# A change to a kernel

A Trainium2 kernel in raw Bass. Each change is traced through the code before it is run; then its result is given, and at the end why.

## The inputs

From the reference program:

~~~python
kernel_name = 'mk_conv_preact_d2_conv_nhwc768_r2_3e757d'
~~~

The reference program's inputs, by name, type and shape:

~~~text
x: float32 [4, 32, 32, 384]
L0_conv_in_proj_w: float32 [384, 384]
L0_conv_conv_w: float32 [192, 1, 3, 3]
L0_conv_conv_b: float32 [192]
L0_conv_x_proj_w: float32 [4, 56, 192]
L0_conv_dt_projs_w: float32 [4, 192, 24]
L0_conv_dt_projs_b: float32 [4, 192]
L0_conv_A_logs: float32 [768, 16]
L0_conv_Ds: float32 [768]
L0_conv_out_norm_g: float32 [192]
L0_conv_out_norm_b: float32 [192]
L0_conv_out_proj_w: float32 [384, 192]
L1_conv_router_w: float32 [4, 384]
L1_conv_router_b: float32 [4]
L1_conv_fc1_w: float32 [4, 96, 384]
L1_conv_fc1_b: float32 [4, 96]
L1_conv_fc2_w: float32 [4, 384, 96]
L1_conv_fc2_b: float32 [4, 384]
~~~

## The kernel

This version passes the check below. Parts that the changes do not touch are left out, as marked.

~~~python
from contextlib import ExitStack
import concourse.bass as bass
from concourse import mybir
F32 = mybir.dt.float32
BF16 = mybir.dt.bfloat16
ALU = mybir.AluOpType
ACT = mybir.ActivationFunctionType
AX_X = mybir.AxisListType.X
P = 128
BATCH = 4
HW = 32
L = HW * HW
# ... lines 13 to 15 left out
DI = 192
HALF = DI - P
# ... lines 18 to 37 left out
BLK = 8
# ... lines 39 to 43 left out
CARRIES = {(2, 11): 0, (2, 12): 1, (2, 14): 2, (2, 15): 3, (3, 8): 4, (3, 11): 5}
ROUND_AT = (7, 10, 13)
ROUNDS = 3
AHEAD = 2
LN2 = 0.693147
LOG_MAX = 80.0
Y_STORED = 16 * 3
LAST_U = UNITS - 1
KINDS = (2, 0, 1)
XD = ((0, 2, 1, 3), (0, 1, 2, 3))
def need(eng, semaphore, value):
    if isinstance(value, int) and value <= 0:
        return
    eng.wait_ge(semaphore, value)
def neighbours(chunk):
    assert C // GN_GROUPS <= P
    return [c for c in range(NC) if abs(c - chunk) <= 1]
def halves():
    return [slice(q * BANK, (q + 1) * BANK) for q in range(L // BANK)]
def unit_of(u):
    return u // 4, u // 2 % 2, u % 2
def chunks_of(u):
    order = [("Z", ch) for ch in range(4)] + [("BT", 0)]
    if u % 2 == 0:
        order += [("UT", ch) for ch in range(4)]
    return order + [("DUP", i) for i in range(2 * CG)]
CHUNK = {}
for _u in range(UNITS):
    for _what in chunks_of(_u):
        CHUNK[(_u, *_what)] = len(CHUNK)
def chunk_slot(what, i):
    return {"Z": (0, 1, 2, 3), "BT": (4,), "UT": (5, 7, 10, 13), "DUP": (15, 16, 17, 18, 19, 20)}[what][i]
def u_load(b, what):
    return 3 * b + ("flat", "turned", "skip").index(what)
def by_block(t):
    return t.rearrange("p (j k) -> p k j", k=BLK)
def turned_from(t):
    return t.rearrange("p (j k w) -> p k w j", k=BLK, w=HW)
def turned_to(t):
    return t.rearrange("p (k w j) -> p k w j", k=BLK, w=HW)
def load_rows(sp, d, keep, shared, u):
    b, o, s = unit_of(u)
    rows = keep["rows"]
    sp.dma_start(rows[0:R], d["xd"][b, o, s * PR:s * PR + R]).then_inc(shared["rows_in"], 16)
    sp.dma_start(rows[PR:PR + N], d["xd"][b, o, 2 * PR + s * N:2 * PR + (s + 1) * N]).then_inc(shared["rows_in"], 16)
def load_u(sp, d, keep, shared, b, what):
    part = slice(b % 2 * HALF, (b % 2 + 1) * HALF)
    src = d["u"][b // 2] if what == "skip" else d["ub"][b // 2, ("flat", "turned").index(what)]
    sp.dma_start(keep["u01"][:], src[b % 2]).then_inc(shared["u_in"], 16)
    for lh in range(2):
        dst, rest = keep["u2"][lh * HALF:(lh + 1) * HALF], src[2, part]
        if what == "skip":
            sp.dma_start(dst, rest[:, halves()[lh]]).then_inc(shared["u_in"], 16)
        else:
            sp.dma_start(dst.rearrange("c (k j) -> c k j", k=BLK),
                         rest.rearrange("c (k r j) -> c k r j", k=BLK, r=2)[:, :, lh]).then_inc(shared["u_in"], 16)
def round_cols(r):
    return slice(r * BANK, (r + 1) * BANK)
def tokens(t, blk):
    return t[:, blk * P:(blk + 1) * P]
class Units:
    def __init__(self, nc, ctx, keep, ys, shared):
        def sb(name, shape, dt=F32):
            return ctx.enter_context(nc.sbuf_tensor("m_" + name, shape, dt))
        def sem(name):
            return ctx.enter_context(nc.semaphore("m_" + name))
        self.nc, self.keep, self.shared = nc, keep, shared
        flat = {k: ys[k][:].rearrange("p a l -> p (a l)") for k in ("y0", "y1")}
        self.zs, self.ez = flat["y0"][:, 0:ROUNDS * BANK], flat["y0"][:, ROUNDS * BANK:]
        self.dt_of = self.zs.rearrange("p (k c) -> p k c", k=BLK)
        self.lnz = flat["y1"][:, 0:ROUNDS * BANK]
        self.dup = (ys["y1"], sb("dup", [P, CG, L]))
        self.wz = flat["y1"][:, ROUNDS * BANK:]
        self.ut = sb("ut", [P, BLK, DI])
        self.dtut = sb("dtut", [P, 2, BLK, DI])
        self.bt = sb("bt", [P, 2, N, BLK])
        self.amin = sb("amin", [P, UNITS // BATCH * STEPS])
        self.aneg = sb("aneg", [P, UNITS // BATCH * STEPS])
        self.dsum = sb("dsum", [P, 2])
        self.dd = keep["area"][:].rearrange("p a l -> p (a l)").rearrange("p (n k j) -> p n k j", n=N, k=BLK)
        self.pm = ctx.enter_context(nc.psum_tensor("m_pm", [P, BANK], F32))
        self.chunk_done = sem("chunk_done")
        self.chunk_taken = sem("chunk_taken")
        self.amin_ready = sem("amin_ready")
        self.aexp_ready = sem("aexp_ready")
        self.aneg_ready = sem("aneg_ready")
        self.dsum_ready = sem("dsum_ready")
        self.abs_ready = sem("abs_ready")
        self.exp_ready = sem("exp_ready")
        self.w_ready = sem("w_ready")
        self.ln_ready = sem("ln_ready")
        self.short_ready = sem("short_ready")
        self.log_ready = sem("log_ready")
        self.floor_ready = sem("floor_ready")
        self.dt_ready = sem("dt_ready")
        self.dtu_ready = sem("dtu_ready")
        self.d_even = sem("d_even")
        self.d_odd = sem("d_odd")
        self.b_row = sem("b_row")
    def build_d(self, eng, tt, u, piece):
        eng.wait_ge(self.chunk_taken, CHUNK[u, "BT", 0] + 1)
        need(eng, self.b_row, STEPS * (u - 1) + 6 * (piece + 1) if u else 0)
        rows_n = slice(4 * piece, 4 * piece + 4)
        shape = [P, 4 * BLK, HALF]
        tt(self.dd[:, rows_n].rearrange("p n k j -> p (n k) j"),
           self.bt[:, u % 2, rows_n].rearrange("p n k -> p (n k)").unsqueeze(2).broadcast_to(shape),
           self.keep["mask"][:].unsqueeze(1).broadcast_to(shape), ALU.mult).then_inc(self.d_odd if piece % 2 else self.d_even, 1)
    def chunk(self, pe, u, what, i):
        b, o, s = unit_of(u)
        pm, rows, u01, u2, eye = self.pm, self.keep["rows"], self.keep["u01"], self.keep["u2"], self.keep["eye"]
        need(pe, self.chunk_taken, CHUNK[u, what, i])
        if what == "Z":
            pe.wait_ge(self.shared["rows_in"], 16 * 2 * (u + 1))
            for x in range(2):
                mm = pe.matmul(pm[:, x * DI:(x + 1) * DI], tokens(rows[0:R + 1], 2 * i + x), self.keep["wdt"][:, o + 2 * s],
                               start=True, stop=True)
        if what == "BT":
            for blk in range(BLK):
                mm = pe.transpose(pm[:, blk * N:(blk + 1) * N], tokens(rows[PR:PR + N], blk), eye[PR:PR + N, PR:PR + N])
        if what == "UT":
# ... lines 164 to 184 stand in the diff
        act.wait_ge(self.chunk_done, CHUNK[u, what, i] + 1)
        if what == "Z":
            need(act, self.dtu_ready, u)
            need(act, self.dt_ready, ROUNDS * u)
            dst, src = self.zs[:, 2 * DI * i:2 * DI * (i + 1)], pm[:, 0:2 * DI]
        if what == "BT":
            need(act, self.d_even, 2 * (u - 1))
            need(act, self.d_odd, 2 * (u - 1))
            dst = self.bt[:, u % 2].rearrange("p n k -> p k n")
            src = pm[:, 0:BLK * N].rearrange("p (k n) -> p k n", k=BLK)
        if what == "UT":
            need(act, self.dtu_ready, u)
            dst, src = self.ut[:, 2 * i:2 * i + 2], pm[:, 0:2 * DI].rearrange("p (x c) -> p x c", x=2)
        if what == "DUP":
            dst, src = self.dup[u % 2][:, i // 2, halves()[i % 2]], pm[:]
        if what == "Z" and u:
            nc.scalar.copy(dst, src)
            nc.scalar.activation(self.ez[:, 2 * DI * i:2 * DI * (i + 1)], src, ACT.Abs).then_inc(self.chunk_taken, 1)
        else:
            nc.scalar.copy(dst, src).then_inc(self.chunk_taken, 1)
    def exponent(self, act, u, part):
        nc, zs, ez = self.nc, self.zs, self.ez
        if part == 0:
            act.wait_ge(self.chunk_taken, CHUNK[u, "Z", 3] + 1)
            nc.scalar.activation(ez, zs, ACT.Abs).then_inc(self.abs_ready, 1)
        if part == 1:
            if u:
                act.wait_ge(self.chunk_taken, CHUNK[u, "Z", 3] + 1)
            else:
                act.wait_ge(self.abs_ready, 1)
            nc.scalar.activation(ez, ez, ACT.Exp, scale=-1.0).then_inc(self.exp_ready, 1)
        if part == 2:
            act.wait_ge(self.exp_ready, u + 1)
            nc.scalar.activation(self.wz, ez, ACT.Identity, bias=1.0).then_inc(self.w_ready, 1)
    def build_rows(self, act, u, piece, lo, hi):
        if lo == 0:
            act.wait_ge(self.chunk_taken, CHUNK[u, "BT", 0] + 1)
            need(act, self.b_row, STEPS * (u - 1) + 6 * (piece + 1) if u else 0)
        for at in range(lo, min(hi, 4 * BLK)):
            n, blk = 4 * piece + at // BLK, at % BLK
            row = self.nc.scalar.activation(self.dd[:, n, blk], self.keep["mask"][:], ACT.Identity,
                                            scale=self.bt[:, u % 2, n, blk:blk + 1])
        if hi >= 4 * BLK:
            row.then_inc(self.d_even, 1)
    def times_u(self, dve, u):
        dve.wait_ge(self.dt_ready, ROUNDS * (u + 1))
        dve.wait_ge(self.chunk_taken, CHUNK[u - u % 2, "UT", 3] + 1)
        need(dve, self.b_row, STEPS * (u - 1))
        self.nc.vector.tensor_tensor(self.dtut[:, u % 2].rearrange("p k c -> p (k c)"), self.zs, self.ut[:].rearrange("p k c -> p (k c)"),
                                     ALU.mult).then_inc(self.dtu_ready, 1)
class Norm:
    def __init__(self, nc, ctx, keep, ys):
        def sb(name, shape):
            return ctx.enter_context(nc.sbuf_tensor("n_" + name, shape, F32))
        def sem(name):
            return ctx.enter_context(nc.semaphore("n_" + name))
        self.nc, self.keep, self.ys = nc, keep, ys
        self.yt, self.sz = (ys[k][:].rearrange("p a l -> p (a l)").rearrange("p (t b c) -> p t b c", b=2, c=DI) for k in ("y1", "y0"))
        self.rest = keep["u01"][:].rearrange("p (t c) -> p t c", c=P)
        self.st = sb("st", [P, TT, 2, 6])
        self.mv = sb("mv", [P, TT, 2, 2])
        self.scale = sb("scale", [P, TT, 2])
        self.shift = sb("shift", [P, TT, 2])
        self.eps = sb("eps", [P, 1])
        self.y_in, self.sz_in = sem("y_in"), sem("sz_in")
        self.yt_done = sem("yt_done")
        self.yt_taken = sem("yt_taken")
        self.eps_ready = sem("eps_ready")
        self.stat_ready = sem("stat_ready")
        self.std_ready = sem("std_ready")
        self.shift_ready = sem("shift_ready")
        self.normal = sem("normal")
        self.gate_ready = sem("gate_ready")
        self.chain = sem("chain")
        self.links = 0
    def link(self, dve, ins):
        self.links += 1
        ins.then_inc(self.chain, 1)
        dve.wait_ge(self.chain, self.links)
    def turn(self, pe, ps, t):
        for kind in range(KIND):
            mm = pe.transpose(ps[:, kind * P:(kind + 1) * P], self.ys["y0"][:, kind, t * P:(t + 1) * P], self.keep["eye"][:])
        mm.then_inc(self.yt_done, 1)
    def take(self, act, ps, pair, t):
        act.wait_ge(self.yt_done, pair * TT + t + 1)
        self.nc.scalar.copy(self.yt[:, t, :, 0:P], ps[:, 0:2 * P].rearrange("p (b c) -> p b c", b=2))
        return self.nc.scalar.copy(self.yt[:, t, :, P:DI], ps[:, 2 * P:3 * P].rearrange("p (b c) -> p b c", b=2))
# ... lines 272 to 296 left out
    def gate(self, dve, pair, half):
        ts = slice(half * TT // 2, (half + 1) * TT // 2)
        whole = self.yt[:, ts].rearrange("p t b c -> p (t b) c")
        shape = [P, TT, DI]
# ... lines 301 to 305 left out
        tt(self.rest[:, ts].rearrange("p t (b c) -> p t b c", b=2), self.yt[:, ts, :, P:DI], self.sz[:, ts, :, P:DI], ALU.mult)
# ... lines 307 to 309 left out
def head(nc, d, keep, keep_from, ys, m, shared):
    with ExitStack() as ctx:
        def sb(name, shape, dt=F32):
            return ctx.enter_context(nc.sbuf_tensor("h_" + name, shape, dt))
        def sem(name):
            return ctx.enter_context(nc.semaphore("h_" + name))
        eye, gavg = keep["eye"], keep["gavg"]
# ... lines 317 to 327 left out
        zt = sb("zt", [P, TT, 2 * DI])
# ... lines 329 to 340 left out
        weights_in = {name: sem(f"{name}_in") for name in ("eye", "gavg", "win", "conv_p", "wx")}
# ... lines 342 to 379 left out
        def _(sp):
# ... lines 381 to 397 left out
            weights(eye=eye)
# ... lines 399 to 441 left out
        def _(pe):
            pe.wait_ge(weights_in["eye"], 16)
# ... lines 444 to 448 left out
            def transposes(b):
                pe.wait_ge(x_in[b], 16)
                for c in range(NC):
                    buf = big_for("T", b, c)
                    for t in range(TT):
                        mm = pe.transpose(buf[:, t * P:(t + 1) * P], xin[b % 2][:, t, c * P:(c + 1) * P], eye[:])
# ... lines 455 to 474 left out
            def in_proj_x(pair, kinds):
                pe.wait_ge(xn_ready, 2 * (pair + 1))
                pe.wait_ge(weights_in["win"], 16)
                for kind in kinds:
                    buf = big_for("X", pair, kind)
                    for q in halves():
# ... lines 481 to 483 left out
                        else:
                            for b in range(2):
                                for c in range(NC):
                                    mm = pe.matmul(buf[b * HALF:(b + 1) * HALF, q], win[:, c, P:DI], xn[b][:, c, q],
                                                   start=(c == 0), stop=(c == NC - 1))
                    mm.then_inc(xh_done, 1)
            def in_proj_z(pair, tiles):
                for t in tiles:
                    i = pair * TT + t
                    need(pe, z_ready, i - 1)
                    for b in range(2):
                        for c in range(NC):
                            mm = pe.matmul(pz[i % 2][:, b * DI:(b + 1) * DI], xn[b][:, c, t * P:(t + 1) * P], win[:, c, DI:C],
                                           start=(c == 0), stop=(c == NC - 1))
                    mm.then_inc(z_done, 1)
            def x_proj(pair, ats):
                pe.wait_ge(weights_in["wx"], 16)
                bufs = [big_for("P", pair, at) for at in ats]
                for q in halves():
# ... lines 503 to 506 left out
                    for at, buf in zip(ats, bufs):
                        o, b = XD[pair][at] // 2, XD[pair][at] % 2
                        rest_rows = slice(b * HALF, (b + 1) * HALF)
# ... lines 510 to 557 left out
        def _(act):
# ... lines 559 to 575 left out
            def silu_z(pair, tiles):
                for t in tiles:
# ... lines 578 to 580 left out
                    nc.scalar.activation(zt[:, t], pz[i % 2][:, 0:2 * DI], ACT.Silu).then_inc(z_ready, 1)
            def silu_conv(pair, kind):
# ... lines 583 to 590 left out
                nc.scalar.activation(xb[0].rearrange("p (k j) -> p k j", k=BLK), by_block(acc[:, kind]),
# ... lines 592 to 594 left out
            def take_xd(pair, at):
# ... lines 596 to 603 left out
                else:
                    nc.scalar.copy(dst[0:3 * PR].rearrange("p (k j) -> p k j", k=BLK), by_block(src[0:3 * PR]))
# ... lines 606 to 634 left out
            for part in range(3):
                m.exponent(act, 0, part)
# ... lines 637 to 666 left out
            m.build_rows(act, 0, 2, 0, 2 * BLK)
# ... lines 668 to 754 left out
def scan(nc, d, keep, ys, m, norm, shared):
    with ExitStack() as ctx:
        def sb(name, shape, dt=F32):
            return ctx.enter_context(nc.sbuf_tensor("s_" + name, shape, dt))
        def sem(name):
            return ctx.enter_context(nc.semaphore("s_" + name))
        eye, u01, u2 = (keep[k] for k in ("eye", "u01", "u2"))
        m.wz = sb("wz", [P, ROUNDS * BANK])[:]
        zs, ez, wz, pm, dd, dtut = m.zs, m.ez, m.wz, m.pm, m.dd, m.dtut
# ... lines 764 to 769 left out
        py = ctx.enter_context(nc.psum_tensor("s_py", [P, L], F32))
# ... lines 771 to 786 left out
        def flow(s):
            return slice(None, None, -1) if s else slice(None)
# ... lines 789 to 791 left out
        def _(sp):
            def load_crow(n):
# ... lines 794 to 796 left out
                for par in range(2):
                    row = d["xd"][b, o, 3 * PR + s * N + 2 * (n % NP) + par]
                    sp.dma_start(crow[par * HALF:(par + 1) * HALF, n % CROWS], row.partition_broadcast(HALF))\
                      .then_inc(crow_in[n % CROWS], 16)
            def store_y(b):
                sp.wait_ge(y_taken, 2 * (taken(b, 1) + 1))
                part = slice(b % 2 * HALF, (b % 2 + 1) * HALF)
                sp.dma_start(d["y"][b // 2, b % 2], y01[:]).then_inc(y_stored[b // 2], 16)
                rows = d["y"][b // 2, 2, part].rearrange("c (h x w) -> x c h w", x=2, w=HW // 2)
                for x in range(2):
                    sp.dma_start(rows[x], y2[x * HALF:(x + 1) * HALF].rearrange("c (h w) -> c h w", w=HW // 2))\
# ... lines 808 to 837 left out
        def _(pe):
            def spread_b(u, i):
# ... lines 840 to 847 left out
                for blk in range(BLK):
                    for r in range(2):
                        here = slice(r * HALF, (r + 1) * HALF)
                        for par in range(2):
                            mm = pe.matmul(pb[par * HALF:(par + 1) * HALF, step % 2, r * BANK + blk:(r + 1) * BANK:BLK],
                                           dtut[here, u % 2, blk, g * HALF:(g + 1) * HALF], dd[here, 2 * n + par, blk],
                                           start=True, stop=True)
                mm.then_inc(b_row, 1)
            def carry(b, piece, made):
                pe.wait_ge(y_added, made)
                if piece < 4:
                    q, w = halves()[piece // 2], piece % 2
                    mm = pe.matmul(py[:, q].rearrange("p (w h) -> p w h", h=HW)[:, w * HW // 4:(w + 1) * HW // 4], eye[:],
                                   y01[:].rearrange("p (h w) -> p w h", w=HW)[:, piece * HW // 4:(piece + 1) * HW // 4],
                                   start=False, stop=False)
                else:
                    for x in range(2):
                        lh = x ^ (piece - 4)
                        here, cols = slice(lh * HALF, (lh + 1) * HALF), slice(x * HW // 2, (x + 1) * HW // 2)
                        mm = pe.matmul(py2[x * HALF:(x + 1) * HALF].rearrange("p (w h) -> p w h", h=HW)[:, :, lh * HW // 2:(lh + 1) * HW // 2],
                                       eye[here, here], y2[here].rearrange("p (h w) -> p w h", w=HW)[:, cols], start=False, stop=False)
                mm.then_inc(y_carried, 1)
                pe.wait_ge(y_carried, len(CARRIES) * b + piece + 1)
            def add_y(n, part):
                b, o, s = unit_of(n // NP)
                first, last = n % (2 * NP) == 0, n % (2 * NP) == 2 * NP - 1
                if first and part == 0:
                    need(pe, y_taken, 2 * taken(b, o))
                at = n % TRIPLES * CG
                pe.wait_ge(hc_ready, 2 * n + (1 if part == 0 else 2))
                need(pe, y_added, CG * n + part)
                for r in range(2):
                    here = slice(r * HALF, (r + 1) * HALF)
                    into = (part + r) % CG
                    opens, closes = first and part == (0, 0, 1)[into], last and part == (2, 1, 2)[into]
                    for x in range(2):
                        if into < 2:
                            dst, src = py[x * HALF:(x + 1) * HALF, halves()[into]], h[here, at + x, halves()[into]]
                        else:
                            dst, src = py2[x * HALF:(x + 1) * HALF], h[here, at + 2, halves()[x]]
                        mm = pe.matmul(dst, eye[here, here], src, start=opens, stop=closes)
# ... lines 889 to 892 left out
            for u in range(UNITS):
                for i in range(STEPS):
# ... lines 895 to 905 left out
                    elif 6 <= i < 6 + TT:
# ... lines 907 to 911 left out
                        norm.turn(pe, pm, t)
# ... lines 913 to 915 left out
        def _(act):
            def logarithm(u, r):
# ... lines 918 to 920 left out
                nc.scalar.activation(pm[:], ez[:, round_cols(r)], ACT.Ln, bias=1.0).then_inc(ln_ready, 1)
            def share(k):
                return 4 * BLK * k // 12
# ... lines 924 to 940 left out
            for u in range(UNITS):
                b, o, s = unit_of(u)
                for i in range(STEPS):
# ... lines 944 to 962 left out
                    if u == LAST_U and 6 <= i < 6 + TT:
                        norm.take(act, pm, 0, i - 6).then_inc(norm.yt_taken, 1)
# ... lines 965 to 968 left out
        def _(dve):
            def softplus(u, r, part):
                at = round_cols(r)
                count = ROUNDS * u + r + 1
                if part == 0:
                    dve.wait_ge(w_ready, u + 1)
                    dve.wait_ge(ln_ready, count)
                    nc.vector.scalar_tensor_tensor(pm[:], wz[:, at], -1.0, pm[:], ALU.add, ALU.subtract).then_inc(short_ready, 1)
                if part == 1:
                    dve.wait_ge(short_ready, count)
                    nc.vector.tensor_tensor(pm[:], ez[:, at], pm[:], ALU.subtract).then_inc(log_ready, 1)
                if part == 2:
                    dve.wait_ge(log_ready, count)
                    nc.vector.scalar_tensor_tensor(pm[:], ez[:, at], LN2, pm[:], ALU.mult, ALU.max).then_inc(floor_ready, 1)
                if part == 3:
                    dve.wait_ge(floor_ready, count)
                    nc.vector.scalar_tensor_tensor(zs[:, at], zs[:, at], 0.0, pm[:], ALU.max, ALU.add).then_inc(dt_ready, 1)
            def take_y(b):
# ... lines 987 to 990 left out
                nc.vector.scalar_tensor_tensor(y01[:], u01[:], dsum[:, 0:1], py[:], ALU.mult, ALU.add).then_inc(y_taken, 1)
                nc.vector.scalar_tensor_tensor(y2[:], u2[:], dsum[:, 1:2], py2[:], ALU.mult, ALU.add).then_inc(y_taken, 1)
# ... lines 993 to 1026 left out
        def _(pool):
            def times_c(n, groups):
# ... lines 1029 to 1031 left out
                here = h[:, at + groups.start:at + groups.stop]
                nc.gpsimd.tensor_tensor(here, here, c.unsqueeze(1).broadcast_to([P, groups.stop - groups.start, L]),
# ... lines 1034 to 1042 left out
def tail(nc, d, keep, ys, norm, shared):
    with ExitStack() as ctx:
        def sb(name, shape, dt=F32):
            return ctx.enter_context(nc.sbuf_tensor("t_" + name, shape, dt))
        def sem(name):
            return ctx.enter_context(nc.semaphore("t_" + name))
        eye, gavg, wout, gam, bet, wr, rb, b1, b2, spread, eyeb = (
            keep[k] for k in ("eye", "gavg", "wout", "gam", "bet", "wr", "rb", "b1", "b2", "spread", "eyeb"))
# ... lines 1051 to 1140 left out
        sums = [s for s in order if s[0] in ("STA", "STB", "LG")]
# ... lines 1142 to 1144 left out
        def together(b):
            return slice(b, BATCH) if b >= 2 else slice(b, b + 1)
# ... lines 1147 to 1158 left out
        def _(sp):
            def load_xt(b, dst, chunks):
                sp.dma_start(dst, d["xt"][b, chunks].rearrange("c p l -> p c l")).then_inc(xt_in[b], 16)
            load_xt(0, area[:, 0:NC], slice(0, NC))
            load_xt(1, area[:, NC:2 * NC], slice(0, NC))
            load_xt(3, area[:, 2 * NC:BLK], slice(0, 2))
            load_xt(3, xt3[:].unsqueeze(1), slice(2, NC))
# ... lines 1166 to 1171 left out
            load_xt(2, area[:, 0:NC], slice(0, NC))
# ... lines 1173 to 1182 left out
        def _(pe):
# ... lines 1184 to 1186 left out
            def gated_back(pair, kind, half):
                pe.wait_ge(norm.gate_ready, 2 * pair + half + 1)
                for t in range(half * TT // 2, (half + 1) * TT // 2):
                    mm = pe.transpose(big_of("BK", pair, kind)[:, t * P:(t + 1) * P], norm.gated(t, kind), eye[:])
# ... lines 1191 to 1194 left out
            def project_rest(b, c, q):
                r = slice(b % 2 * HALF, (b % 2 + 1) * HALF)
# ... lines 1197 to 1234 left out
            def logits(b):
                pe.wait_ge(small_taken, little.index(("LR", b)) + 1)
                need(pe, lg_ready, b)
                for j in range(TURN):
                    mm = pe.transpose(stat[:, LOGITS + j * P:LOGITS + (j + 1) * P], lrow[:, j * P:(j + 1) * P], eye[:])
# ... lines 1240 to 1258 left out
            def second_layer(b, t):
# ... lines 1260 to 1263 left out
                tok = slice(t * P, (t + 1) * P)
# ... lines 1265 to 1268 left out
                for c in range(NC):
                    mm = pe.matmul(ps[:, c * P:(c + 1) * P], x1[:, b, c, tok], eye[:], start=False, stop=(c == NC - 1),
# ... lines 1271 to 1478 left out
def kept(nc, ctx, d):
    def sb(name, shape, dt=F32):
        return ctx.enter_context(nc.sbuf_tensor("k_" + name, shape, dt))
    keep = dict(
        eye=sb("eye", [P, P]), eyeb=sb("eyeb", [P, P], BF16), gavg=sb("gavg", [P, NC * NC, P]),
        wout=sb("wout", [P, 2, C]),
        gam=sb("gam", [P, DI]), bet=sb("bet", [P, DI]), wr=sb("wr", [P, NC, PR]), rb=sb("rb", [P, EXPERTS]),
# ... lines 1486 to 1488 left out
    keep["area"] = sb("area", [P, BLK, L])
    keep["rows"] = sb("rows", [2 * PR, L])
    keep["ones"] = keep["rows"][R:R + 1]
    keep["u01"] = sb("u01", [P, L])
    keep["u2"] = sb("u2", [P, BANK])
    keep["wdt"] = sb("wdt", [R + 1, DIRS, DI])
    keep["apar"] = sb("apar", [P, DIRS * STEPS])
    keep["dpar"] = sb("dpar", [P, 2, DIRS])
    keep["mask"] = sb("mask", [P, HALF])
# ... lines 1498 to 1501 left out
def bass_vision_mamba_moe(nc, x, eye, win, wx, gavg, conv_p, ones, wdt, apar, dpar, mask, wout, ln_g, ln_b, wr, rb, w1, b1, w2, b2, spread, eyeb, out):
    def scratch(name, shape, dt=F32):
        return nc.dram_tensor("scratch_" + name, shape, dt, kind="Internal").ap()
    d = dict(
        x=x.rearrange("b h w c -> b (h w) c"), eye=eye, win=win, wx=wx, gavg=gavg, conv_p=conv_p, ones=ones, wdt=wdt,
        apar=apar, dpar=dpar, mask=mask, wout=wout, ln_g=ln_g, ln_b=ln_b, wr=wr, rb=rb, w1=w1, b1=b1, w2=w2, b2=b2, spread=spread, eyeb=eyeb,
        out=out.rearrange("b h w c -> b (h w) c"),
        xt=scratch("xt", (BATCH, NC, P, L)), sz=scratch("sz", (PAIRS, P, TT, 2 * DI)),
# ... lines 1510 to 1513 left out
        def sem(name):
            return ctx.enter_context(nc.semaphore(name))
# ... lines 1516 to 1529 left out
def lay_out(np, a):
# ... lines 1531 to 1533 left out
    o["eye"] = np.eye(P, dtype=f)
# ... lines 1535 to 1541 left out
    for r in range(2):
        w = xw[2 * r:2 * r + 2]
        for at, part in ((r * PR, slice(0, R)), (2 * PR + r * N, slice(R, R + N)), (3 * PR + r * N, slice(R + N, R + 2 * N))):
            cols = slice(at, at + part.stop - part.start)
            wx[:, 0, :, cols] = w[:, 0:P, part]
            wx[:, 1, 0:HALF, cols] = wx[:, 1, HALF:P, cols] = w[:, P:, part]
# ... lines 1548 to 1551 left out
    cp = np.concatenate([by_kind(a["L0_conv_conv_w"].reshape(DI, 9).T), by_kind(a["L0_conv_conv_b"][None])], -1)
    o["conv_p"] = np.ascontiguousarray(cp.transpose(1, 0, 2))
    wdt = np.zeros((R + 1, DIRS, DI), f)
# ... lines 1555 to 1557 left out
    logs = a["L0_conv_A_logs"].reshape(DIRS, CG, HALF, NP, 2)
    o["apar"] = np.ascontiguousarray(logs.transpose(4, 2, 0, 1, 3).reshape(P, DIRS * STEPS))
    skips = a["L0_conv_Ds"].reshape(DIRS, DI)
    o["dpar"] = np.ascontiguousarray(by_kind(skips)[[0, 2]].transpose(1, 0, 2))
    o["mask"] = np.concatenate([np.eye(HALF, dtype=f)] * 2)
# ... lines 1563 to 1578 left out
    o["eyeb"] = o["eye"].astype(np.dtype("bfloat16"))
    return o
_INS = ["x", "eye", "win", "wx", "gavg", "conv_p", "ones", "wdt", "apar", "dpar", "mask", "wout", "ln_g", "ln_b", "wr", "rb", "w1", "b1", "w2",
# ... lines 1582 to 1600 left out
~~~

## The check

Each version is built for the chip and then run in the instruction-level simulator with its race detector on. The run must end, and the outputs must be finite and agree with the reference within bounds. A version can fail by a data race, a semaphore race, a deadlock, NaN or inf, wrong values, a read of memory that it has not written, or a refusal by the build. The simulator fills memory that was never written with NaN and refuses most reads of bytes that still belong to an earlier tile. The race detector takes semaphore waits and drains, with what follows from them, as order. Queue order serves between TensorE's matmuls and transposes, except in the row-tile case below; on another engine it does not order a compute instruction's write after an earlier compute instruction's read, whatever the distance. It also counts as data races, when nothing orders them, two engines on one PSUM bank and 32-partition quadrant, reads included; two matmuls from different row tiles of one tiling mode into one bank and quadrant; and two Pool instructions in which different Q7 cores both read or both write the same 16 partitions, the cores being counted from each operand's start partition. A wait on an engine's compute instruction covers its earlier compute instructions. Most reads of SBUF or PSUM bytes last written under another tensor's name are refused, padding included.

## Change 1, to the kernel above

~~~diff
--- before.py
+++ after.py
@@ -164,21 +164,25 @@
             if u and i:
                 need(pe, self.dt_ready, ROUNDS * u + i - 1)
             pe.wait_ge(self.shared["u_in"], 16 * 3 * (u_load(b, ("flat", "turned")[o]) + 1))
-            for lh in range(2):
-                part = slice(lh * HALF, (lh + 1) * HALF)
-                for x in range(2):
-                    blk = 2 * i + x
-                    pe.matmul(pm[part, x * DI + P:(x + 1) * DI], u2[part, blk * HALF:(blk + 1) * HALF], eye[part, part],
-                              start=True, stop=True)
-                mm = pe.transpose(pm[:, lh * DI:lh * DI + P], tokens(u01[:], 2 * i + lh), eye[:])
+            for x in range(2):
+                blk = 2 * i + x
+                for toks in range(2):
+                    out = slice(toks * HALF, (toks + 1) * HALF)
+                    pe.matmul(pm[out, x * DI + P:(x + 1) * DI], u2[out, blk * HALF:(blk + 1) * HALF], eye[out, out], start=True, stop=True)
+                for swap in range(2):
+                    for toks in range(2):
+                        out = slice(toks * HALF, (toks + 1) * HALF)
+                        part = slice((toks ^ swap) * HALF, (toks ^ swap) * HALF + HALF)
+                        mm = pe.matmul(pm[out, x * DI + part.start:x * DI + part.stop], tokens(u01[part], blk)[:, out], eye[part, part],
+                                       start=True, stop=True)
         if what == "DUP":
             pe.wait_ge(self.dt_ready, ROUNDS * (u + 1))
             g, r = i // 2, i % 2
             here = slice(r * HALF, (r + 1) * HALF)
             for blk in range(BLK):
-                group = self.dt_of[here, blk, g * HALF:(g + 1) * HALF]
-                pe.matmul(pm[HALF:P, blk::BLK], group, eye[here, here], start=True, stop=True)
-                mm = pe.transpose(pm[0:HALF, blk::BLK], group, eye[here, here])
+                for par in range(2):
+                    mm = pe.matmul(pm[par * HALF:(par + 1) * HALF, blk::BLK], self.dt_of[here, blk, g * HALF:(g + 1) * HALF], eye[here, here],
+                                   start=True, stop=True)
         mm.then_inc(self.chunk_done, 1)
     def take_chunk(self, act, u, what, i):
         nc, pm = self.nc, self.pm
~~~

### Trace

1. Hunks.
- UT branch of `chunk`: two diagonal `u2` matmuls and one full `pe.transpose` per `lh` become, per `x`, two `u2` matmuls and four 64×64 matmuls on halves of `u01`. Touches `pm` (one bank if BANK = 512), `u01`, `u2`, `eye`, and the instruction that carries `chunk_done`.
- DUP branch: `pe.transpose(pm[0:HALF, blk::BLK], ...)` becomes a plain matmul, now issued before the `pm[HALF:P]` one. Touches `pm`, `dt_of`, `eye[here, here]`, `chunk_done`.

2. Constants. P = 128, DI = 192, HALF = 64, BLK = 8, L = 1024. The line defining BANK is left out. `pm[.., blk::BLK]` takes 64 output columns from `eye[here, here]`, so BANK / 8 = 64 and BANK = 512. `pm` is `[128, 512]` fp32, 2 KiB per partition, one bank. All writes of both hunks land in that bank.

3. Waits. No wait is added or removed; the removed lines contain none. `need(pe, self.chunk_taken, ...)`, the `dt_ready` waits and the `u_in` wait stand ahead of the loops as before. `mm.then_inc(self.chunk_done, 1)` fires once per chunk, so the CHUNK counts are unchanged. `mm` is the last instruction issued in both branches. No semaphore count moves, and no new wait can deadlock.

4. UT values, `u01` part. The old transpose gave `pm[t, lh*DI + c] = u01[c, blk*128 + t]`. New: lhsT is `tokens(u01[part], blk)[:, out]`, 64 channels by 64 tokens; rhs is `eye[part, part]`, a 64×64 identity. The result at partition t of `out`, column `x*DI + part.start + c`, is `u01[part.start + c, blk*128 + out.start + t]`. The four (toks, part) pairs cover 128 tokens by 128 channels. For i = 0 blk is 0 and 1; for i = 3 it is 6 and 7, with last token column 1023, inside L. Values match the old layout.

5. UT values, `u2` part. `out` takes the role of the old `part`; the same four (half, x) combinations are issued in another order. Columns 128..191 for x = 0, 320..383 for x = 1; `u2` columns up to 8·64 = 512. Every matmul has `start=True, stop=True` on its own columns; clearing the bits leaves the data of the others in place. Nothing accumulates in this chunk.

6. Tile positions. The Trainium skill, "TensorE: Matmul & The Clock Gate", states that the row tile comes from the start partition of the operands and the column tile from the start partition of the output. Sequence for x = 0, as (row tile, output partitions, columns):
- A0: `u2[0:64]`, row 0, out 0–63, cols 128–191.
- A1: `u2[64:128]`, row 64, out 64–127, cols 128–191.
- swap 0, toks 0: part 0:64, row 0, out 0–63, cols 0–63.
- swap 0, toks 1: part 64:128, row 64, out 64–127, cols 64–127.
- swap 1, toks 0: part = 0^1 → 64:128, row 64, out 0–63, cols 64–127.
- swap 1, toks 1: part = 1^1 → 0:64, row 0, out 64–127, cols 0–63.
All six are 64×64 tiles, one tiling mode. lhsT and rhs start on the same partition in each, and the starts are 0 or 64, so the positions are legal.

7. Do two row tiles write one bank and quadrant with nothing between them? Quadrants 0 and 1 (partitions 0–63) are written by A0 and (swap 0, toks 0) from row tile 0, then by (swap 1, toks 0) from row tile 64. Quadrants 2 and 3 are written by A1 and (swap 0, toks 1) from row tile 64, then by (swap 1, toks 1) from row tile 0. The loops contain no `then_inc` and no `wait_ge`; the single increment comes after the last matmul. The columns differ, but the Trainium skill, "PSUM — Partial Sum Buffer", states that different row tiles may not access one bank at the same time, that software must synchronise them, and that such writes to one bank and quadrant raise the collision error or give wrong sums; a different address in the bank does not help. The check's rules say queue order serves between TensorE instructions except across row tiles, and count exactly this pair as a race. One intervening matmul, (swap 0, toks 1), is neither a wait nor a drain. The swap 1 matmuls are unordered against the earlier ones.

8. Why the old code did not have this pair. Its 64×64 matmuls used `part` for operands and output alike, so row tile 0 wrote only partitions 0–63 and row tile 64 only 64–127. The transposes were full 128×128, another tiling mode, under queue order. The printed `add_y` does cross row tiles, but for r = 0 and r = 1 `into` differs, so the destinations are different banks, and `need(pe, y_added, CG * n + part)` separates calls. `carry` waits on `y_carried` after each piece. The new loop has no such separation.

9. When it is met. `chunks_of(0)` contains UT chunks since 0 % 2 = 0. Unit 0: Z is CHUNK 0–3, BT is 4, UT is 5–8, DUP is 9 onward. The first UT chunk (u = 0, i = 0, x = 0, blk = 0) reaches its fifth matmul with the conflict against the first and third. It repeats at the x = 0 to x = 1 boundary: A0 of x = 1 from row 0 follows the row 64 write to partitions 0–63. It recurs for i = 1..3 and every even u. The lines calling `chunk` are left out; the CHUNK table puts these chunks on the path.

10. DUP hunk. Within one chunk r = i % 2 is fixed, so all 16 matmuls share row tile `here`; par selects column tile 0 or 64, disjoint quadrants. The output is `dt_of[here, blk, g-block]` transposed, the same as the existing `pm[HALF:P]` matmul and the old transpose. Strided output `blk::8`, 64 columns, last index 7 + 63·8 = 511, inside the bank. Between chunks r alternates, so partitions 0–63 now see 64×64 matmuls from both row tiles; `need(pe, self.chunk_taken, CHUNK[u, what, i])` closes that, because the take of the previous chunk waited on `chunk_done`, and a wait on the last PE instruction covers the earlier ones. `dt_of` is a view of `zs`, covered by `pe.wait_ge(self.dt_ready, ROUNDS * (u + 1))`. This hunk is sound.

11. Reads and space. `u01` and `u2` are read over the same bytes, and `eye` only within the bytes read before, under the same names, behind the `u_in` wait. The taker reads `pm[:, 0:384]`, fully written by steps 4 and 5. No allocation changes. Operands are fp32 in SBUF, outputs fp32 in PSUM.

12. Forecast. The build should accept both hunks and the arithmetic matches the old layout. The one fault is the pair in step 7: matmuls from row tiles 0 and 64 of the 64×64 mode into the same quadrants of the `pm` bank with no wait or drain between. It is present on every schedule and is met in the first UT chunk of unit 0, before any output. The expected failure is a data race of the PSUM bank kind.

Verdict before the run: it fails with a data race (chance of passing: 4 in 100).

### Result

The version failed with a data race.

~~~text
PsumBankConflict: PSUM bank conflict (core 0): PE WRITE(m_pm) and the earlier PE WRITE(m_pm) both use PSUM bank 0, partitions 0-31, and nothing orders them: the earlier instruction is PE instruction #283 and engine PE is only synchronized with PE instructions through #276. PSUM collision: two Tensor Engine matmuls from different row tiles (stationary operands at SBUF partitions 0 and 64, tiling mode 64x64) write the same PSUM bank quadrant (partitions 0-63 and 0-63) without ordering. The PE array runs different row tiles of one tiling mode concurrently; on trn2 this is NRT error 1004 (PSUM_COLLISION) at 4 or more fp32 columns per matmul and silently wrong sums at 1-2 columns.
Prior Instruction I-521 :  PE Matmult out=[dt.float32@m_pm_set:[[512, 64], [1, 64]]] in=[dt.float32@k_eye_set:[[128, 64], [1, 64]], dt.float32@k_u01_set:[[1024, 64], [1, 64]]] start_tensor_calc=True stop_tensor_calc=True tile_size=(64, 64) tile_position=(0, 0) 
Current Instruction I-523 :  PE Matmult out=[dt.float32@m_pm_set+64:[[512, 64], [1, 64]]] in=[dt.float32@k_eye_set+8256:[[128, 64], [1, 64]], dt.float32@k_u01_set+65536:[[1024, 64], [1, 64]]] start_tensor_calc=True stop_tensor_calc=True tile_size=(64, 64) tile_position=(64, 0) 
~~~

## Trying a fix

Step 7 found it: I-521 is swap 0, toks 0 (tile_position (0, 0)), I-523 is swap 1, toks 0 (tile_position (64, 0), m_pm+64); both write partitions 0-63 of bank 0, and PE #283 lies beyond #276. Completion of every same-side product must precede the swapped ones.

~~~diff
--- before.py
+++ after.py
@@ -125,4 +125,5 @@
         self.chunk_done = sem("chunk_done")
         self.chunk_taken = sem("chunk_taken")
+        self.straight_done = sem("straight_done")
         self.amin_ready = sem("amin_ready")
         self.aexp_ready = sem("aexp_ready")
@@ -165,15 +166,17 @@
                 need(pe, self.dt_ready, ROUNDS * u + i - 1)
             pe.wait_ge(self.shared["u_in"], 16 * 3 * (u_load(b, ("flat", "turned")[o]) + 1))
-            for x in range(2):
-                blk = 2 * i + x
-                for toks in range(2):
-                    out = slice(toks * HALF, (toks + 1) * HALF)
-                    pe.matmul(pm[out, x * DI + P:(x + 1) * DI], u2[out, blk * HALF:(blk + 1) * HALF], eye[out, out], start=True, stop=True)
-                for swap in range(2):
+            for swap in range(2):
+                for x in range(2):
+                    blk = 2 * i + x
                     for toks in range(2):
                         out = slice(toks * HALF, (toks + 1) * HALF)
                         part = slice((toks ^ swap) * HALF, (toks ^ swap) * HALF + HALF)
+                        if swap == 0:
+                            pe.matmul(pm[out, x * DI + P:(x + 1) * DI], u2[out, blk * HALF:(blk + 1) * HALF], eye[out, out], start=True, stop=True)
                         mm = pe.matmul(pm[out, x * DI + part.start:x * DI + part.stop], tokens(u01[part], blk)[:, out], eye[part, part],
                                        start=True, stop=True)
+                if swap == 0:
+                    mm.then_inc(self.straight_done, 1)
+                    pe.wait_ge(self.straight_done, 4 * (u // 2) + i + 1)
         if what == "DUP":
             pe.wait_ge(self.dt_ready, ROUNDS * (u + 1))
~~~

With swap outermost, each quadrant sees one row tile until the wait on straight_done, then the other; chunk_taken separates chunks. UT occurs four times per even unit, so 4 * (u // 2) + i + 1 matches the increments and cannot wait on a later one. All 64x64 products stay. The one new cost is a semaphore, whose supply rests on left-out lines; DUP keeps one row tile per chunk, so no second fault is expected. Chance of passing: 92 in 100.

The patched version passed the check.

The pass confirms the wait and the count `4 * (u // 2) + i + 1` in the simulator; the patched version was not run on a chip. It cures the fault and keeps every 64×64 product. "The one new cost is a semaphore" is false: `pe.wait_ge` also gives up overlap between the two passes. "must precede" is too strong: only products from the other row tile into the same quadrants need that order. DUP was not tested alone.

## Why change 1 failed

The deciding rule stands in the Trainium skill, "PSUM — Partial Sum Buffer": different row tiles may not use one bank and quadrant at once, disjoint columns included, and software must order them. Before the change, `part` chose operands and output of the UT branch's 64×64 matmuls alike; its transposes were full 128×128, another tiling mode. At 64 columns per matmul a chip can raise error 1004 when the two overlap (not run).

The trace in hindsight. The forecast of a data race was right. Steps 6 and 7 decided it and hold. Step 2 inferred BANK = 512, since the line defining it is left out, and the message's row length in `pm` confirms it. Step 9 rested on left-out callers of `chunk`; offset 65536 leaves no token offset, which fits blk = 0. The further pair in step 9, at the boundary from x = 0 to x = 1, is the same fault and is absent from the patched version, which issues all `u2` matmuls under `swap == 0`. That version keeps the DUP hunk and passes, as step 10 expected.

To carry over. Where TensorE instructions use less than the full 128×128 array, as when a full transpose is split into 64×64 matmuls, list each one's operand start partition and output partitions. Two different row tiles of one tiling mode that write one PSUM bank and quadrant need an order between them, even on disjoint columns: a semaphore wait, direct or through another engine, or a drain, that covers the earlier matmul.
